# A change to a kernel

A Trainium2 kernel in raw Bass. Each change is traced through the code before it is run; then its result is given, and at the end why.

## The inputs

From the reference program:

~~~python
kernel_name = 'mk_early_fusion_d1_tok_img1024_r4_0dfabd'
~~~

The reference program's inputs, by name, type and shape:

~~~text
x: float32 [16, 3, 128, 128]
txt: float32 [16, 77, 256]
L0_tok_ln1_g: float32 [768]
L0_tok_ln1_b: float32 [768]
L0_tok_W: float32 [256, 768]
L0_tok_b: float32 [256]
L0_tok_ln2_g: float32 [256]
L0_tok_ln2_b: float32 [256]
L0_attn_wq: float32 [256, 256]
L0_attn_bq: float32 [256]
L0_attn_wk: float32 [256, 256]
L0_attn_bk: float32 [256]
L0_attn_wv: float32 [256, 256]
L0_attn_bv: float32 [256]
L0_attn_wp: float32 [256, 256]
L0_attn_bp: float32 [256]
L0_ffn_W1: float32 [8, 256, 512]
L0_ffn_b1: float32 [8, 512]
L0_ffn_W3: float32 [8, 256, 512]
L0_ffn_b3: float32 [8, 512]
L0_ffn_W2: float32 [8, 512, 256]
L0_ffn_b2: float32 [8, 256]
L0_ffn_Wg: float32 [256, 8]
L0_ffn_bg: float32 [8]
L0_ffn_Wf: float32 [256, 256]
L0_ffn_bf: float32 [256]
~~~

## The kernel

This version passes the check below. Parts that the changes do not touch are left out, as marked.

~~~python
import concourse.bass as bass
from concourse import mybir
from contextlib import ExitStack
from collections import namedtuple
import math
Step = namedtuple("Step", "j half quarter z x")
def early_fusion_block(nc, A, out):
    fp32 = mybir.dt.float32
    bf16 = mybir.dt.bfloat16
    fp16 = mybir.dt.float16
    ALU = mybir.AluOpType
    ACT = mybir.ActivationFunctionType
    AX = mybir.AxisListType
    P = 128
# ... lines 15 to 19 left out
    T = IMG + TXT
    TL = T - P
    N = B * T
    D = 256
    KD = D // P
    H, HD = 16, 16
    E, HID = 8, 512
    MH = HID // P
    NI = G
    NT = NI + (TXT + 7) // 8
# ... lines 30 to 35 left out
    QG = [(0, 0, 8), (0, 8, 8), (1, 0, 6), (1, 6, 5), (1, 11, 5), (2, 0, 16)]
    PART = [(0, IMG), (IMG, T - LAST), (T - LAST, T)]
    SROWS = 3 * HD
    TS = 160
    NS = 3
    WM = KD * HID
# ... lines 42 to 47 stand in the diff
        return P if i < NT - 1 else B * LAST
    def flat_cols(v, g):
        part, b0, n = g
        return v.rearrange("p (b t) -> p b t", t=T)[:, b0:b0 + n, PART[part][0]:PART[part][1]]
    def tile_cols(v, g):
        part, b0, n = g
# ... lines 54 to 77 left out
    with ctx:
        def sb(name, shape, dt=fp32):
            return ctx.enter_context(nc.sbuf_tensor(name, shape, dt))
        def sem(name):
            return ctx.enter_context(nc.semaphore(name))
        ident = sb("ident", [P, P])
# ... lines 84 to 88 left out
        tri = sb("tri", [P, E, E])
        ones = sb("ones", [P, P])
        onesb = sb("onesb", [P, P], bf16)
        before = sb("before", [P, P], bf16)
# ... lines 93 to 120 left out
        arena = sb("arena", [P, SQ + SK + H * P])
# ... lines 122 to 142 left out
        wp = sb("wp", [P, KD, D])
        wf = sb("wf", [P, KD, D])
        wg = sb("wg", [P, KD, E])
        st = sb("st", [P, NT, 3, 6])
        mv = sb("mv", [P, NT, 2])
        ve = sb("ve", [P, NT])
        sd = sb("sd", [P, NT])
        rstd = sb("rstd", [P, NT])
# ... lines 151 to 160 left out
        VW = 2 * H * (HD + 1)
        Vm_flat = sb("Vm", [P, NS * VW], fp16)
        Vm = Vm_flat[:, :].rearrange("p (z s h d) -> p z s h d", z=NS, s=2, h=H)
# ... lines 164 to 176 left out
        aT = xnT
        xn2 = arena[:, 0:NT * D].rearrange("p (t d) -> p t d", t=NT)
        x2hl = shared_c[:, :].bitcast(fp16).rearrange("p (t s d) -> p t s d", t=NT, s=2)
        X0 = NT * D
        ss = arena[:, X0:X0 + 2 * HID].rearrange("p (z n) -> p z n", z=2)
        x2f = arena[:, X0 + 2 * HID:X0 + 2 * HID + 2 * D].rearrange("p (z k n) -> p z k n", z=2, k=KD)
# ... lines 183 to 200 left out
        mt = arena[:, X0 + 2 * D:X0 + 4 * D].rearrange("p (z d) -> p z d", z=2)
        ot = arena[:, X0 + 4 * D:X0 + 6 * D].rearrange("p (z d) -> p z d", z=2)
        i32 = mybir.dt.int32
        E0, EW = X0 + 9 * D, NT * E
        def per_expert(k, dt=fp32):
            t = arena[:, E0 + k * EW:E0 + (k + 1) * EW]
# ... lines 207 to 217 stand in the diff
        tile_f = sb("tile_f", [P, 2, NT])
        tile_h = sb("tile_h", [P, 2, NT], fp16)
# ... lines 220 to 226 stand in the diff
        tbase = sb("tbase", [P, E])
        tend = sb("tend", [P, E])
        jge = attended[:, 0:NST * E].rearrange("p (j e) -> p j e", e=E)
        jcol = pl_words[:, 0:8 * NST].rearrange("p (r j) -> p r j", j=NST)
        src_i = sb("src_i", [P, NST], i32)
# ... lines 232 to 234 left out
        def bank(k, n=512):
            return ps[:, 512 * k:512 * k + n]
        s_ws = sem("wtok_in"); s_img = sem("image_in"); s_par = sem("params_in"); s_col = sem("columns_in"); s_row = sem("rows_in"); s_wt2 = sem("weights_in")
        s_txt = sem("text_in"); s_wf = sem("wf_in"); s_zero = sem("zeros_out"); s_vout = [sem("v_out0"), sem("v_out1")]; s_qkout = sem("qk_out")
        s_stack = [sem(f"stack_in{z}") for z in range(NS)]; s_mrow = [sem("mrow_in0"), sem("mrow_in1")]
        s_we = [sem("expert_w_in0"), sem("expert_w_in1")]; s_out = [sem("out_done0"), sem("out_done1")]
# ... lines 241 to 254 stand in the diff
        a_hi = sem("qk_hi"); a_vh = sem("v_hi"); a_ph = sem("exp_hi"); a_ex = sem("exp_done"); a_aT = sem("attnT_copied"); a_wh = sem("w_hi")
        a_x2 = sem("x2f_copied"); a_x2h = sem("x2_hi"); a_ge = sem("gate_exp"); a_xh = sem("x_hi"); a_t3 = sem("h3_copied")
        a_s = sem("silu_done"); a_sh = sem("s_hi"); a_b = sem("biases_copied"); a_m = sem("first_weighed"); a_fT = sem("mixT_copied")
        p_wt = sem("wT_done"); p_cr = sem("crow_done"); p_tT = sem("patchT_done"); p_emb = sem("embed_done")
        p_xT = sem("xnT_done"); p_v = sem("v_done"); p_qk = sem("qk_done"); p_S = sem("S_done"); p_St = sem("St_done")
        p_mT = sem("mT_done"); p_pv = sem("pv_done"); p_aT = sem("attnT_done"); p_pj = sem("proj_done")
        p_x2 = sem("x2T_done"); p_lg = sem("logits_done"); p_inv = sem("slots_inverted"); p_cnt = sem("counts_done")
        p_X = sem("xT_done"); p_H3 = sem("h3_done"); p_H1 = sem("h1_done"); p_T = sem("sT_done"); p_O = sem("y_done")
        p_b = sem("biasT_done"); p_bv = sem("bvWp_done"); p_fT = sem("mixT_done"); p_f = sem("final_done")
# ... lines 264 to 287 left out
        def _(sp):
            sp.dma_start(wtok[:, :, :], A["L0_tok_W"].rearrange("(m p) f -> p m f", p=P)).then_inc(s_ws, 16)
            for c in range(C):
                sp.dma_start(shared_a[:, 2048 * c:2048 * (c + 1)],
                             A["x"][:, c, :, :].rearrange("b (hh y) x -> b hh (y x)", y=PS)).then_inc(s_img, 16)
            sp.wait_ge(d_h0, 1)
            for j in range(NT - NI):
                i = NI + j
                sp.dma_start(h[0:tile_rows(i), i, :], A["txt"][:, 8 * j:min(8 * j + 8, TXT), :]).then_inc(s_txt, 16)
            for w, name in enumerate(("wq", "wk", "wv", "wp")):
                sp.dma_start(wqkv[:, w, :, :] if w < 3 else wp[:, :, :], A["L0_attn_" + name].rearrange("(k p) n -> p k n", p=P)).then_inc(s_wt2, 16)
            sp.dma_start(wg[:, :, :], A["L0_ffn_Wg"].rearrange("(k p) n -> p k n", p=P)).then_inc(s_wt2, 16)
            for n, i in enumerate(ORDER):
                sp.wait_ge(d_v, n + 1)
                sp.dma_start(dram_tile(v_dram, i), vt[0:tile_rows(i), n % 2, :, :, :].rearrange("p s h d -> p (s h d)")
                             ).then_inc(s_vout[n % 2], 16)
            sp.wait_ge(c_br, 4)
            sp.dma_start(zero_dram[:, :, :], Qs[SROWS:SROWS + 2, 0, :, 0:T]).then_inc(s_zero, 16)
            for w in range(4):
                sp.wait_ge(d_lo, len(QG) * (w + 1))
                for k in range(2):
                    sp.dma_start(qk_dram[w // 2, k, P * (w % 2):P * (w % 2) + P, :], qk[:, w, k, :]).then_inc(s_qkout, 16)
            sp.wait_ge(s_vout[0], 16 * (NT // 2))
            sp.wait_ge(s_vout[1], 16 * (NT // 2))
            sp.wait_ge(s_qkout, 16 * 8)
            sp.wait_ge(s_zero, 16)
            def load_stack(b):
                z = b % NS
                if b >= NS:
                    sp.wait_ge(p_St, 3 * (b - NS) + 3)
                    sp.dma_start(stack(Qs, b, slice(0, H), slice(0, T), SROWS, SROWS + 2), zero_dram[:, :, :]).then_inc(s_stack[z], 16)
                t0 = b * T
                for w, dst, parts in ((0, Qs, (0, 1, 0)), (1, Ks, (0, 0, 1))):
                    for r, s in enumerate(parts):
                        sp.dma_start(stack(dst, b, slice(0, H), slice(0, T), HD * r, HD * (r + 1)),
                                     qk_dram[w, s, :, t0:t0 + T].rearrange("(h d) t -> d h t", d=HD)
                                     ).then_inc(s_stack[z], 16)
                if b >= NS:
                    sp.wait_ge(p_pv, b - NS + 1)
                sp.dma_start(Vm[:, z, :, :, :].rearrange("p s h d -> p (s h d)"), v_dram[b, 0:P, :]).then_inc(s_stack[z], 16)
                sp.dma_start(Vl[:, z, :, :, :].rearrange("p s h d -> p (s h d)"), v_dram[b, P:T, :]).then_inc(s_stack[z], 16)
            def load_mrow(b):
                sp.wait_ge(d_mT, b + 1)
                sp.wait_ge(p_S, 3 * b + 3)
                sp.dma_start(stack(Qs, b, slice(0, H), slice(0, T), SROWS, SROWS + 2), mT[:, b % 2, :]).then_inc(s_mrow[b % 2], 16)
# ... lines 333 to 336 left out
            for b in range(B):
                if b + 1 < B:
                    load_mrow(b + 1)
                if b + NS < B:
                    load_stack(b + NS)
# ... lines 342 to 348 stand in the diff
            sp.wait_ge(s_y[0], 16 * ((NST + 1) // 2))
            sp.wait_ge(s_y[1], 16 * (NST // 2))
            for g, (t0, n) in enumerate(GG):
                full = n if t0 + n < NT else n - 1
                for k in range(2):
                    o = NP * k + P * t0
                    sp.dma_start(gy[k][:, t0:t0 + full, :], y_dram[o:o + P * full, :].rearrange("(t p) d -> p t d", p=P)
                                 ).then_inc(s_gy[g], 16)
                    if full < n:
                        o += P * full
                        sp.dma_start(gy[k][0:tile_rows(NT - 1), NT - 1, :], y_dram[o:o + tile_rows(NT - 1), :]).then_inc(s_gy[g], 16)
            for i in range(NT):
                sp.wait_ge(d_o, i + 1)
                sp.dma_start(dram_tile(out, i), ot[0:tile_rows(i), i % 2, :]).then_inc(s_out[i % 2], 16)
            sp.wait_ge(s_out[0], 16 * (NT // 2))
            sp.wait_ge(s_out[1], 16 * (NT // 2))
        @block.gpsimd
        def _(pool):
            nc.gpsimd.memset(ones[:, :], 1.0)
            nc.gpsimd.memset(ident[:, :], 0.0).then_inc(c_i0, 1)
            pool.wait_ge(c_i0, 1)
            nc.gpsimd.affine_select(out=ident[:, :], in_=ident[:, :], compare_op=ALU.not_equal, fill=1.0, base=0,
                                    pattern=[[-1, P]], channel_multiplier=1).then_inc(c_id, 1)
            for k, name in ((BP, "L0_attn_bp"), (BF, "L0_ffn_bf")):
                pool.dma_start(rows_h[:, k, :], A[name].rearrange("(o n) -> o n", o=1).to_broadcast([P, D])).then_inc(s_par, 16)
            pool.dma_start(bg_row[:, :], A["L0_ffn_bg"].rearrange("(o n) -> o n", o=1).to_broadcast([P, E])).then_inc(s_par, 16)
# ... lines 375 to 377 left out
            for t, v in ((identb, 0.0), (identh, 0.0), (mask_q, 0.0), (mask_k, 0.0), (mask_l, 0.0),
                         (onesb, 1.0), (before, 0.0), (jmask, 1.0), (qsel, 0.0), (bmask, 1.0), (brow, 0.0)):
                nc.gpsimd.memset(t[:, :], v)
            for t, v in ((tri, 1.0), (sel, 0.0), (qtmp, 0.0)):
# ... lines 382 to 413 left out
            nc.gpsimd.tensor_scalar(place[:, 0, :], jv[:, 0:NT], 1.0, 1.0, ALU.mult, ALU.add)
            nc.gpsimd.tensor_scalar(place[:, 1, :], jv[:, 0:NT], 1.0, 1.0 + NT, ALU.mult, ALU.add)
# ... lines 416 to 422 left out
            nc.gpsimd.tensor_copy(brow[0:E, :], braw[0:E, :]).then_inc(c_br, 1)
            pool.wait_ge(c_br, 1)
            nc.gpsimd.tensor_copy(brow[32:32 + E, :], braw[32:32 + E, :]).then_inc(c_br, 1)
            pool.wait_ge(c_br, 2)
            nc.gpsimd.tensor_tensor(brow[32:32 + E, :], braw[32:32 + E, :], brow[32:32 + E, :], ALU.subtract).then_inc(c_br, 1)
            pool.wait_ge(c_br, 3)
            pool.wait_ge(p_emb, NI)
            nc.gpsimd.memset(Qs, 0.0)
            nc.gpsimd.memset(Ks, 1.0).then_inc(c_br, 1)
            pool.wait_ge(d_xn, NT)
            pool.wait_ge(d_bp, 1)
            nc.gpsimd.tensor_tensor(h[:, :, :], h[:, :, :], rows_h[:, BP:BP + 1, :].to_broadcast([P, NT, D]), ALU.add).then_inc(c_hb, 1)
# ... lines 435 to 442 left out
            for u in range(6 * E):
                pool.wait_ge(a_wh, u + 1)
                o = WU * (u % 6)
                nc.gpsimd.tensor_tensor(wres[:, 1, u // 6, o:o + WU], stage[:, u % 2, :], wres[:, 0, u // 6, o:o + WU],
                                        ALU.subtract).then_inc(c_w, 1)
                if u + 2 < 6 * E:
                    pool.wait_ge(c_w, u + 1)
                    load_w(u + 2)
# ... lines 451 to 456 stand in the diff
                gather(j)
            pool.wait_ge(d_x2, NT)
            nc.gpsimd.tensor_tensor(h[:, :, :], h[:, :, :], rows_h[:, BF:BF + 1, :].to_broadcast([P, NT, D]), ALU.add).then_inc(c_hf, 1)
            for j in range(NST):
                if j + NX < NST:
# ... lines 462 to 467 left out
        def _(act):
            for w, name in enumerate(("L0_tok_ln1_g", "L0_tok_ln1_b")):
                act.dma_start(lnraw[2 * w:2 * w + 2, :], A[name].rearrange("(hf n) -> hf n", hf=2)).then_inc(s_col, 16)
            for w, name in enumerate(("L0_attn_bq", "L0_attn_bk", "L0_attn_bv")):
                act.dma_start(bqkv_raw[2 * w:2 * w + 2, :], A[name].rearrange("(m p) -> m p", p=P)).then_inc(s_col, 16)
            for k, name in ((BTOK, "L0_tok_b"), (G2, "L0_tok_ln2_g"), (B2, "L0_tok_ln2_b")):
                act.dma_start(rows[:, k, :], A[name].rearrange("(o n) -> o n", o=1).to_broadcast([P, D])).then_inc(s_row, 16)
# ... lines 475 to 479 left out
            for k, (lo, hi) in enumerate(((0, 2), (2, NI))):
                act.wait_ge(d_ve, k + 1)
                nc.scalar.activation(sd[:, lo:hi], ve[:, lo:hi], ACT.Sqrt).then_inc(a_sd, 1)
            for i in range(NI):
                if i == 3:
                    act.wait_ge(d_ve, 3)
                    nc.scalar.activation(sd[:, NI:NT], ve[:, NI:NT], ACT.Sqrt).then_inc(a_sd, 1)
# ... lines 487 to 490 left out
            def values_hi(n):
# ... lines 492 to 494 left out
                m = tile_rows(ORDER[n])
                nc.scalar.copy(vt[0:m, n % 2, 0, :, 0:HD], bank(6 + n % 2, D)[0:m, :].rearrange("p (h d) -> p h d", h=H)).then_inc(a_vh, 1)
            act.wait_ge(c_const, 1)
            for n, i in enumerate(ORDER):
                if n == 2:
                    act.wait_ge(d_ve, 4)
                    nc.scalar.activation(sd[:, 0:NI], ve[:, 0:NI], ACT.Sqrt).then_inc(a_sd, 1)
                if n == 6:
                    act.wait_ge(d_ve, 5)
                    nc.scalar.activation(sd[:, 0:NI], ve[:, 0:NI], ACT.Sqrt).then_inc(a_sd, 1)
                act.wait_ge(p_xT, n + 1)
                r = tile_rows(i)
# ... lines 507 to 516 left out
            def keep_attended(b):
                act.wait_ge(p_aT, b + 1)
                o = bank(7, KD * T).rearrange("p (k t) -> p k t", k=KD)
                nc.scalar.copy(tile_order(aT, b, 0), o[:, :, 0:IMG].rearrange("p k (hh w) -> p k hh w", w=G))
                nc.scalar.copy(tile_order(aT, b, 1), o[:, :, IMG:T - LAST].rearrange("p k (j t) -> p k j t", t=8))
                nc.scalar.copy(tile_order(aT, b, 2), o[:, :, T - LAST:T]).then_inc(a_aT, 1)
            for b in range(B):
                for hf in range(2):
                    act.wait_ge(p_St, 3 * b + hf + 1)
                    for q in range(2):
                        if 4 * b + 2 * hf >= 2:
                            act.wait_ge(d_pl, 5 * b + 2 * hf + q - 1 if hf else 5 * b - 2 + q)
# ... lines 529 to 536 left out
                if b:
                    act.wait_ge(d_pl, 5 * b)
# ... lines 539 to 541 left out
                act.wait_ge(a_ex, 5 * b + 5)
                nc.scalar.copy(plw[:, 0, :, :, :].rearrange("p k h q -> p (k h q)"), pl_words[:, :]).then_inc(a_ph, 1)
                if b:
                    keep_attended(b - 1)
                for u in range(3 * b, 3 * (b + 1)):
                    act.wait_ge(s_we[u % 2], 16 * (u // 2 + 1))
# ... lines 548 to 571 stand in the diff
                at_least(act, p_H1, t.j - 1)
                nc.scalar.copy(xt[:, t.z, :, :, :].rearrange("p s k n -> p (s k n)"), bank(3, D).bitcast(fp16)).then_inc(a_xh, 1)
            def expert(t):
                act.wait_ge(p_H3, t.j + 1)
                at_least(act, d_u, t.j)
                nc.scalar.copy(t3, bank(0)).then_inc(a_t3, 1)
# ... lines 578 to 587 left out
            def weigh_first(i):
# ... lines 589 to 591 left out
                m = tile_rows(i)
# ... lines 593 to 595 left out
            for i in range(NT):
# ... lines 597 to 599 left out
                m = tile_rows(i)
# ... lines 601 to 604 left out
        def _(dve):
            V = nc.vector
            steps = [0]
            def link(ins):
                steps[0] += 1
                ins.then_inc(d_, 1)
                dve.wait_ge(d_, steps[0])
            V.memset(h[:, NT - 1, :], 0.0).then_inc(d_h0, 1)
            dve.wait_ge(s_img, 16 * C)
            def patch_stats(lo, hi, wait):
# ... lines 615 to 621 left out
                V.tensor_scalar(ve[:, lo:hi], mv[:, lo:hi, 1], EPS, None, ALU.add).then_inc(d_ve, 1)
                dve.wait_ge(a_sd, wait)
                link(V.reciprocal(rstd[:, lo:hi], sd[:, lo:hi]))
            def patch_norm(i):
                if i >= 2:
                    dve.wait_ge(p_tT, i - 1)
                V.tensor_scalar(tokn[:, i % 2, :].rearrange("p (c y x) -> p c y x", c=C, y=PS),
                                img[:, :, :, PS * i:PS * (i + 1)],
                                mv[:, i, 0:1], rstd[:, i:i + 1], ALU.subtract, ALU.mult).then_inc(d_tok, 1)
# ... lines 631 to 634 left out
            def norm_begin(lo, hi):
                for i in range(lo, hi):
                    last = V.bn_aggr(mv[:, i, :], st[:, i, 0, :])
                link(last)
                V.tensor_scalar(ve[:, lo:hi], mv[:, lo:hi, 1], EPS, None, ALU.add).then_inc(d_ve, 1)
            def norm_end(lo, hi, wait):
                dve.wait_ge(a_sd, wait)
                link(V.reciprocal(rstd[:, lo:hi], sd[:, lo:hi]))
# ... lines 643 to 647 left out
            for f in range(FC):
                V.tensor_scalar(wTg[:, f, :], wT[:, f, :], ln1(f, 0), None, ALU.mult).then_inc(d_wg, 1)
                V.tensor_scalar(wTb[:, f, :], wT[:, f, :], ln1(f, 1), None, ALU.mult).then_inc(d_wg, 1)
# ... lines 651 to 666 left out
            def take_v(n):
                dve.wait_ge(a_vh, n + 1)
                m = tile_rows(ORDER[n])
                V.tensor_tensor(vt[0:m, n % 2, 1, :, 0:HD], bank(6 + n % 2, D)[0:m, :].rearrange("p (h d) -> p h d", h=H),
                                vt[0:m, n % 2, 0, :, 0:HD], ALU.subtract).then_inc(d_v, 1)
            def block_norm(n):
# ... lines 673 to 675 left out
                V.tensor_scalar(xn[:, n % 2, :], h[:, i, :], mv[:, i, 0:1], rstd[:, i:i + 1],
                                ALU.subtract, ALU.mult).then_inc(d_xn, 1)
            def image_norms(n):
# ... lines 679 to 687 left out
                if n in (2, 3):
                    V.tensor_tensor(h[:, half, :], h[:, half, :], rows[:, G2:G2 + 1, :].to_broadcast([P, NI // 2, D]), ALU.mult).then_inc(d_g, 1)
                if n in (4, 5):
                    dve.wait_ge(d_g, 2)
                    V.tensor_tensor(h[:, half, :], h[:, half, :], rows[:, B2:B2 + 1, :].to_broadcast([P, NI // 2, D]), ALU.add).then_inc(d_g, 1)
# ... lines 693 to 707 left out
            for u in range(4 * len(QG)):
                w, g = u // len(QG), QG[u % len(QG)]
                dve.wait_ge(a_hi, u + 1)
                V.scalar_tensor_tensor(out=flat_cols(qk[:, w, 1, :], g), in0=qk_bank(u), scalar=bqk[:, w:w + 1],
                                       in1=flat_cols(qk[:, w, 0, :], g), op0=ALU.add, op1=ALU.subtract).then_inc(d_lo, 1)
            dve.wait_ge(p_bv, 1)
            dve.wait_ge(s_par, 16 * NPAR)
            V.tensor_tensor(rows_h[:, BP, :], bank(6, D), rows_h[:, BP, :], ALU.add).then_inc(d_bp, 1)
            def maxima(b, part):
# ... lines 717 to 731 left out
                V.scalar_tensor_tensor(out=mall[:, :, 1, :], in0=mx[:, :, :], scalar=-1.0, in1=mall[:, :, 0, :],
                                       op0=ALU.mult, op1=ALU.subtract).then_inc(d_mc, 1)
# ... lines 734 to 736 left out
                V.tensor_copy(mT[:, b % 2, :], bank(5)[0:2 * H, 512 - T:512]).then_inc(d_mT, 1)
            def normalise(b):
# ... lines 739 to 745 left out
                V.tensor_tensor(at[:, :, :], main[:, :, 0:HD], rd[:, :].unsqueeze(2).to_broadcast([P, H, HD]), ALU.mult)
                for k in range(KD):
                    last = V.scalar_tensor_tensor(out=atl[0:QR, k, :].rearrange("p (h d) -> p h d", d=HD), in0=rest[:, k, :, 0:HD],
                                                  scalar=rdl[0:QR, k:k + 1],
                                                  in1=bmask[0:QR, :].unsqueeze(2).to_broadcast([QR, H // KD, HD]),
                                                  op0=ALU.mult, op1=ALU.mult)
                last.then_inc(d_at, 1)
            def exp_lo(b, u):
                dve.wait_ge(a_ph, 5 * b + u + 1)
                if u < 4:
                    hs = slice(HQ * u, HQ * (u + 1))
                    V.tensor_tensor(pw[:, 1, hs, :].rearrange("p h q -> p (h q)"), pm[u % 2],
                                    pw[:, 0, hs, :].rearrange("p h q -> p (h q)"), ALU.subtract).then_inc(d_pl, 1)
                else:
                    V.tensor_tensor(plw[:, 1, :, :, :].rearrange("p k h q -> p (k h q)"), pl_words[:, :],
                                    plw[:, 0, :, :, :].rearrange("p k h q -> p (k h q)"), ALU.subtract).then_inc(d_pl, 1)
            dve.wait_ge(c_const, 1)
            link(V.reduce_sum(qsel2[:, :], qtmp[:, :, :].rearrange("p h q -> p q h"), AX.X))
            for part in range(3):
                maxima(0, part)
            for b in range(B):
# ... lines 767 to 772 left out
                exp_lo(b, 0)
                exp_lo(b, 1)
                if b + 1 < B:
                    maxima(b + 1, 2)
                for u in range(2, 5):
# ... lines 778 to 797 stand in the diff
                dve.wait_ge(p_lg, t1)
                link(V.tensor_tensor(ln, bank(4 + g % 2, n * E).rearrange("p (t e) -> p t e", e=E),
# ... lines 800 to 824 stand in the diff
            link(V.tensor_tensor(before_e, tiles_of[:, :].unsqueeze(1).to_broadcast([P, E, E]),
                                 tri[:, :, :].rearrange("p a b -> p b a"), ALU.mult))
            link(V.reduce_sum(tbase[:, :], before_e, AX.X))
            link(V.tensor_tensor(tend[:, :], tbase[:, :], tiles_of[:, :], ALU.add))
            link(V.tensor_scalar(tbase[:, :], tbase[:, :], float(P), None, ALU.mult))
            link(V.tensor_tensor(slots[:, :, :], bank(6, NT * E).rearrange("p (t e) -> p t e", e=E),
                                 tbase[:, :].unsqueeze(1).to_broadcast([P, NT, E]), ALU.add))
            for k in range(2):
                last = V.scalar_tensor_tensor(out=pick[:, k, :, :], in0=rk[:, :, :], scalar=float(k), in1=slots[:, :, :],
                                              op0=ALU.is_equal, op1=ALU.mult)
            link(last)
            link(V.reduce_sum(slot_f[:, :, :], pick[:, :, :, :], AX.X))
            link(V.tensor_copy(slot_i[:, :, :], slot_f[:, :, :]))
            link(V.tensor_scalar(slot_i[:, :, :], slot_i[:, :, :], 7, None, ALU.logical_shift_right))
            V.tensor_copy(tile_h[:, :, :], slot_i[:, :, :])
            link(V.tensor_copy(tile_f[:, :, :], slot_i[:, :, :]))
            link(V.scalar_tensor_tensor(out=slot_f[:, :, :], in0=tile_f[:, :, :], scalar=-float(P), in1=slot_f[:, :, :],
                                        op0=ALU.mult, op1=ALU.add))
            M = 2 * NT
            th = tile_h[:, :, :].rearrange("p k t -> p (k t)").unsqueeze(2).to_broadcast([P, M, NST])
            dve.wait_ge(p_x2, NT)
            link(V.tensor_tensor(tile_of[:, :, 1, :], th, jh[:, :].unsqueeze(1).to_broadcast([P, M, NST]), ALU.is_equal))
            V.tensor_tensor(tile_of[:, :, 0, :], tile_of[:, :, 1, :],
                            place[:, :, :].rearrange("p k t -> p (k t)").unsqueeze(2).to_broadcast([P, M, NST]), ALU.mult
                            ).then_inc(d_, 1)
            steps[0] += 1
            dve.wait_ge(d_, steps[0])
            V.tensor_scalar(tile_of[:, :, 1, :], tile_of[:, :, 1, :], pv, None, ALU.mult).then_inc(d_oh, 1)
            for m in range(M):
                V.tensor_scalar(pos_of[:, m, :], posv[:, :], slot_f[:, m // NT, m % NT:m % NT + 1], None, ALU.is_equal).then_inc(d_oh, 1)
            one = slice(0, 1)
            link(V.tensor_tensor(jge[one, :, :], jv[one, :].unsqueeze(2).to_broadcast([1, NST, E]),
                                 tend[one, :].unsqueeze(1).to_broadcast([1, NST, E]), ALU.is_ge))
            link(V.reduce_sum(jcol[one, 7, :], jge[one, :, :], AX.X))
            V.tensor_scalar(tab[:, :], jcol[one, 7, :], float(E - 1), None, ALU.min).then_inc(d_tab, 1)
            for k in range(2):
                last = V.scalar_tensor_tensor(out=pick[:, k, :, :], in0=rk[:, :, :], scalar=float(k), in1=lg[:, :, :],
                                              op0=ALU.is_equal, op1=ALU.mult)
            link(last)
            link(V.reduce_sum(gate[:, :, :], pick[:, :, :, :], AX.X))
# ... lines 865 to 867 left out
            V.scalar_tensor_tensor(out=jcol[:, 1, :], in0=jcol[:, 0, :], scalar=float(P), in1=part, op0=ALU.mult, op1=ALU.add)
            V.tensor_scalar(jcol[:, 2, :], jcol[:, 0, :], float(NT + 1), -float(NP), ALU.is_ge, ALU.mult)
            link(V.scalar_tensor_tensor(out=jcol[:, 3, :], in0=jcol[:, 0, :], scalar=1.0, in1=empty, op0=ALU.is_lt, op1=ALU.mult))
            V.tensor_tensor(jcol[:, 4, :], jcol[:, 1, :], jcol[:, 2, :], ALU.add)
            link(V.tensor_tensor(jcol[:, 5, :], jcol[:, 1, :], jcol[:, 3, :], ALU.add))
            V.tensor_scalar(src_i[:, :], jcol[:, 4, :], -float(P), 0.0, ALU.add, ALU.max)
            V.tensor_scalar(dst_i[:, :], jcol[:, 5, :], -float(P), None, ALU.add).then_inc(d_xi, 1)
            def split_s(t):
                dve.wait_ge(a_sh, t.j + 1)
                at_least(dve, p_T, t.j - 1)
                V.tensor_tensor(sl[:, t.z, :], ss[:, t.z, :], sh[:, t.z, :], ALU.subtract).then_inc(d_sl, 1)
# ... lines 879 to 886 left out
            def expert(t):
# ... lines 888 to 892 left out
                V.tensor_tensor(uu, bank(1), t3, ALU.mult).then_inc(d_u, 1)
# ... lines 894 to 900 left out
            def finish(i):
# ... lines 902 to 905 left out
                V.tensor_tensor(ot[0:m, i % 2, :], bank(2 + i % 2, D)[0:m, :], h[0:m, i, :], ALU.add).then_inc(d_o, 1)
            def weigh_second(i):
                m = tile_rows(i)
                dve.wait_ge(a_m, i + 1)
                V.scalar_tensor_tensor(out=mt[0:m, i % 2, :], in0=gy[1][0:m, i, :], scalar=gate[0:m, 1, i:i + 1],
                                       in1=mt[0:m, i % 2, :], op0=ALU.mult, op1=ALU.add).then_inc(d_mt, 1)
# ... lines 912 to 918 left out
        def _(pe):
            mm = nc.tensor.matmul
            tr = nc.tensor.transpose
# ... lines 922 to 1001 left out
            def scores(b, part):
# ... lines 1003 to 1011 left out
                if part < 2:
                    for q in range(2):
                        for j in range(4):
                            hd = 8 * part + 4 * q + j
                            mm(bank(q)[:, P * j:P * (j + 1)], stack(Qs, b, hd, slice(0, P)), stack(Ks, b, hd, slice(0, P)),
                               start=(j == 0), stop=False)
                        last = mm(bank(q), identb[:, :], mask_q[:, :].unsqueeze(1).to_broadcast([P, 4, P]), start=False, stop=True)
                    last.then_inc(p_S, 1)
                    return
                for g, (s0, sn) in enumerate(((0, 3), (3, 1))):
                    for j in range(4):
                        o = ps[32 * j:32 * j + 32, 512 * g:512 * g + sn * T]
                        for s in range(sn):
                            hd = 4 * (s0 + s) + j
                            mm(o[:, T * s:T * (s + 1)], stack(Qs, b, hd, slice(P, P + 32)),
                               stack(Ks, b, hd, slice(0, T)), start=(s == 0), stop=False, tile_position=(0, 32 * j))
                        last = mm(o.rearrange("p (s t) -> p s t", t=T)[:, :, P:T], identb[0:32, 0:32],
                                  mask_l[:, P:T].unsqueeze(1).to_broadcast([32, sn, TL]), start=False, stop=True,
                                  tile_position=(0, 32 * j))
                last.then_inc(p_S, 1)
            def shifted(b, part):
# ... lines 1033 to 1036 left out
                if part < 2:
                    for q in range(2):
                        for j in range(4):
                            hd = 8 * part + 4 * q + j
                            mm(bank(2 + q)[:, P * j:P * (j + 1)], stack(Ks, b, hd, slice(0, P)), stack(Qs, b, hd, slice(0, P)),
                               start=(j == 0), stop=False)
                        last = mm(bank(2 + q), identb[:, :], mask_k[:, :].unsqueeze(1).to_broadcast([P, 4, P]), start=False, stop=True)
                    last.then_inc(p_St, 1)
                    return
                for hd in range(H):
                    mm(bank(4)[:, TL * hd:TL * (hd + 1)], stack(Ks, b, hd, slice(0, P)), stack(Qs, b, hd, slice(P, T)),
                       start=(hd == 0), stop=(hd == H - 1))
                o = ps[0:TL, 2048 + H * TL:2048 + 2 * H * TL]
                for hd in range(H):
                    mm(o[:, TL * hd:TL * (hd + 1)], stack(Ks, b, hd, slice(P, T)), stack(Qs, b, hd, slice(P, T)),
                       start=(hd == 0), stop=False)
                last = mm(o, identb[0:TL, 0:TL], mask_k[0:TL, 0:TL].unsqueeze(1).to_broadcast([TL, H, TL]), start=False, stop=True)
                last.then_inc(p_St, 1)
            def maxrows(b):
                pe.wait_ge(d_mc, b + 1)
                if b >= 2:
                    pe.wait_ge(d_at, b - 1)
                o = bank(5)[0:2 * H, 512 - T:512]
                mm(o[:, 0:P], mall[:, 0, :, :].rearrange("p s h -> p (s h)"), identh[:, :], start=True, stop=True)
# ... lines 1061 to 1077 stand in the diff
                    for x, y in terms:
                        mm(o, plw[:, x, 0, hs, :].rearrange("p h q -> p (h q)"),
                           Vm[:, z, y, hs, :].rearrange("p h d -> p (h d)"), start=(x + y == 0), stop=False)
                        last = mm(o, plw[0:TL, x, 1, hs, :].rearrange("p h q -> p (h q)"),
                                  Vl[:, z, y, hs, :].rearrange("p h d -> p (h d)"), start=False, stop=(x == 1))
                last.then_inc(p_pv, 1)
            def attended(b):
                pe.wait_ge(d_at, b + 1)
# ... lines 1086 to 1088 left out
                for k in range(KD):
                    tr(o[:, k, 0:P], at[:, :, :].rearrange("p h d -> p (h d)")[:, P * k:P * (k + 1)], ident[:, :])
                    last = mm(o[:, k, P:T], atl[0:QR, k, :], qsel2[0:QR, :], start=True, stop=True)
# ... lines 1092 to 1105 left out
                shifted(b, 1)
                if b + 1 < B:
                    scores(b + 1, 2)
                shifted(b, 2)
                if b + 1 < B:
                    maxrows(b + 1)
# ... lines 1112 to 1158 stand in the diff
                last = mm(bank(1, 2 * NST), pos_of[0:m, i, :], tile_of[0:m, i, :, :].rearrange("p v j -> p (v j)"), start=(i == 0),
                          stop=(i == 2 * NT - 1))
            last.then_inc(p_inv, 1)
            def transpose_x(t):
                pe.wait_ge(s_xg[t.x], t.quarter * 16 + 16)
                for c in range(2 * KD):
                    last = tr(bank(3, D).bitcast(fp16)[:, P * c:P * (c + 1)], xg[:, t.x, P * c:P * (c + 1)], identh[:, :])
                last.then_inc(p_X, 1)
            def hidden(o, e, w, z, done):
                mm(o, sel[:, bass.ds(e, 1), :].rearrange("p e n -> p (e n)"), brow[:, HID * w:HID * (w + 1)], start=True, stop=False)
                for k in range(KD):
                    c = KD * HID * w + HID * k
                    for x, s in ((0, 0), (0, 1), (1, 0)):
                        last = mm(o, xt[:, z, x, k, :], wres[:, s, bass.ds(e, 1), c:c + HID].rearrange("p e n -> p (e n)"),
                                  start=False, stop=(k == KD - 1 and x == 1))
                last.then_inc(done, 1)
            def transpose_s(t):
                pe.wait_ge(d_sl, t.j + 1)
                at_least(pe, d_sT, t.j)
                for s, src in enumerate((sh, sl)):
                    for m in range(MH):
                        o = P * (MH * s + m)
                        last = tr(bank(2).bitcast(fp16)[:, o:o + P], src[:, t.z, P * m:P * (m + 1)], identh[:, :])
                last.then_inc(p_T, 1)
            def expert_out(t, e):
# ... lines 1184 to 1186 left out
                mm(o, sel[:, bass.ds(e, 1), :].rearrange("p e n -> p (e n)"), brow[:, 2 * HID:2 * HID + D], start=True, stop=False)
                for m in range(MH):
                    c = 2 * KD * HID + D * m
                    for x, s in ((0, 0), (0, 1), (1, 0)):
                        last = mm(o, sT[:, t.z, x, m, :], wres[:, s, bass.ds(e, 1), c:c + D].rearrange("p e n -> p (e n)"),
# ... lines 1192 to 1196 left out
            def expert(t):
                if is_step(t, 0, NST - 4) or (not isinstance(t.j, int) and t.x == 3):
                    held["this"] = expert_of(t)
                    held["last"] = None if is_step(t, 0) else expert_of(shifted_step(t, -1))
                e, last_e = held["this"], held["last"]
# ... lines 1202 to 1215 left out
            pe.wait_ge(c_w, 6 * E)
            pe.wait_ge(d_tab, 1)
# ... lines 1218 to 1261 left out
~~~

## The check

Each version is built for the chip and then run in the instruction-level simulator with its race detector on. The run must end, and the outputs must be finite and agree with the reference within bounds. A version can fail by a data race, a semaphore race, a deadlock, NaN or inf, wrong values, a read of memory that it has not written, or a refusal by the build. The simulator fills memory that was never written with NaN and refuses most reads of bytes that still belong to an earlier tile. The race detector takes semaphore waits and drains, with what follows from them, as order. Queue order serves between TensorE's matmuls and transposes, except in the row-tile case below; on another engine it does not order a compute instruction's write after an earlier compute instruction's read, whatever the distance. It also counts as data races, when nothing orders them, two engines on one PSUM bank and 32-partition quadrant, reads included; two matmuls from different row tiles of one tiling mode into one bank and quadrant; and two Pool instructions in which different Q7 cores both read or both write the same 16 partitions, the cores being counted from each operand's start partition. A wait on an engine's compute instruction covers its earlier compute instructions. Most reads of SBUF or PSUM bytes last written under another tensor's name are refused, padding included.

## Change 1, to the kernel above

~~~diff
--- before.py
+++ after.py
@@ -42,6 +42,7 @@
     WE = 2 * KD * HID + MH * D
     NST = (2 * N + E * (P - 1)) // P
     GG = [(0, 6), (6, 6), (12, 6)]
+    GR = [(0, 12), (12, 6)]
     QR = H // KD * TL
     ORDER = list(range(NI, NT)) + list(range(NI))
     def tile_rows(i):
@@ -207,11 +208,10 @@
             return (t if dt == fp32 else t.bitcast(dt)[:, 0:EW]).rearrange("p (t e) -> p t e", e=E)
         lg, rk = per_expert(0), per_expert(1)
         chosen = per_expert(2, bf16)
-        tally = per_expert(3, bf16)
         slots = per_expert(4)
         gs = sb("gs", [P, NT])
-        CW = 6 * E * E
-        cmp1, cmp2 = (Vm_flat[:, CW * k:CW * (k + 1)].bitcast(bf16).rearrange("p (t a b) -> p t a b", t=6, a=E) for k in range(2))
+        CW = GR[0][1] * E * E
+        cmp1, cmp2 = (Vm_flat[:, CW * k:CW * (k + 1)].bitcast(bf16).rearrange("p (t a b) -> p t a b", b=E, a=E) for k in range(2))
         pick = arena[:, E0 + 5 * EW:E0 + 7 * EW].rearrange("p (k t e) -> p k t e", k=2, t=NT)
         slot_f = sb("slot_f", [P, 2, NT])
         slot_i = sb("slot_i", [P, 2, NT], i32)
@@ -220,7 +220,7 @@
         place = sb("place", [P, 2, NT], fp16)
         jh = sb("jh", [P, NST], fp16)
         gate = sb("gate", [P, 2, NT])
-        more = Vm_flat[:, 2 * CW:2 * CW + E * NT].bitcast(bf16).rearrange("p (e t) -> p e t", e=E)
+        more = per_expert(3, bf16).rearrange("p t e -> p (t e)").rearrange("p (e t) -> p e t", e=E)
         tiles_of = sb("tiles_of", [P, E])
         before_e = pick[:, 0, 0:E, :]
         zero_dram = nc.dram_tensor("zero_scratch", (2, H, T), fp16, kind="Internal").ap()
@@ -241,14 +241,13 @@
         s_x2 = sem("x2_out"); s_xg = [sem(f"xg_in{z}") for z in range(NX)]; s_y = [sem("y_out0"), sem("y_out1")]
         s_gy = [sem(f"outputs_in{g}") for g in range(3)]
         c_const = sem("consts_ready"); c_id = sem("ident_ready"); c_i0 = sem("consts_step"); c_hb = sem("h_plus_bp"); c_hf = sem("h_plus_bf")
-        c_w = sem("w_split"); c_br = sem("brow_step")
+        c_w = sem("w_split"); c_x2l = sem("x2_lo"); c_br = sem("brow_step")
         d_ = sem("vector_steps"); d_h0 = sem("h_tail_zeroed")
         d_ve = sem("var_ready"); d_wg = sem("wT_scaled"); d_crow = sem("crow_ready")
         d_tok = sem("patch_normed"); d_emb = sem("embed_taken"); d_xn = sem("xn_ready"); d_v = sem("v_ready")
         d_lo = sem("qk_lo"); d_pl = sem("exp_lo"); d_bp = sem("bp_ready"); d_g = sem("image_scaled"); d_mx = sem("max_taken"); d_mc = sem("max_rows_split")
-        d_mT = sem("mT_ready"); d_at = sem("attn_normed"); d_pr = sem("proj_added"); d_x2 = sem("xn2_ready")
-        d_lg = sem("logits_shifted"); d_ch = sem("choice_ready"); d_x2l = sem("x2_lo")
-        d_tab = sem("table_ready"); d_oh = sem("pairs_marked"); d_xi = sem("rows_known")
+        d_mT = sem("mT_ready"); d_at = sem("attn_normed"); d_pr = sem("residual_measured"); d_r = sem("residual_added"); d_x2 = sem("xn2_ready")
+        d_lg = sem("logits_shifted"); d_ch = sem("choice_ready");         d_tab = sem("table_ready"); d_oh = sem("pairs_marked"); d_xi = sem("rows_known")
         d_u = sem("u_ready"); d_sl = sem("s_lo"); d_sT = sem("sT_copied"); d_y = sem("y_ready")
         d_mt = sem("mixed_ready"); d_o = sem("o_ready")
         a_wt = sem("wT_copied"); a_sd = sem("std_ready"); a_tT = sem("patchT_copied"); a_xT = sem("xnT_copied")
@@ -342,7 +341,7 @@
             sp.wait_ge(d_pl, 5 * B)
             sp.dma_start(wf[:, :, :], A["L0_ffn_Wf"].rearrange("(k p) n -> p k n", p=P)).then_inc(s_wf, 16)
             for g, (t0, n) in enumerate(GG):
-                sp.wait_ge(d_x2l, g + 1)
+                sp.wait_ge(c_x2l, g + 1)
                 sp.dma_start(x2_dram[P * t0:P * (t0 + n), :].rearrange("(t p) n -> p t n", p=P),
                              x2hl[:, t0:t0 + n, :, :].rearrange("p t s d -> p t (s d)")).then_inc(s_x2, 16)
             sp.wait_ge(d_y, NST)
@@ -451,6 +450,10 @@
             def gather(j):
                 pool.indirect_dma_start(out=xg[:, j % NX, :], out_offset=None, in_=x2_dram[:, :],
                                         in_offset=bass.IndirectOffsetOnAxis(ap=src_i[:, j:j + 1], axis=0)).then_inc(s_xg[j % NX], 16)
+            for g, (t0, n) in enumerate(GG):
+                pool.wait_ge(a_x2h, g + 1)
+                nc.gpsimd.tensor_tensor(x2hl[:, t0:t0 + n, 1, :], xn2[:, t0:t0 + n, :], x2hl[:, t0:t0 + n, 0, :], ALU.subtract
+                                        ).then_inc(c_x2l, 1)
             pool.wait_ge(s_x2, 16 * len(GG))
             pool.wait_ge(d_xi, 1)
             for j in range(NX):
@@ -548,24 +551,30 @@
                     o = WU * (u % 6)
                     nc.scalar.copy(wres[:, 0, u // 6, o:o + WU], stage[:, u % 2, :]).then_inc(a_wh, 1)
             keep_attended(B - 1)
-            act.wait_ge(d_ve, 6)
-            nc.scalar.activation(sd[:, :], ve[:, :], ACT.Sqrt).then_inc(a_sd, 1)
+            def norm_root(g):
+                t0, n = GG[g]
+                act.wait_ge(d_ve, 6 + g)
+                nc.scalar.activation(sd[:, t0:t0 + n], ve[:, t0:t0 + n], ACT.Sqrt).then_inc(a_sd, 1)
+            norm_root(0)
+            norm_root(1)
             for i in range(NT):
+                if i == 6:
+                    norm_root(2)
                 act.wait_ge(p_x2, i + 1)
                 if i >= 2:
                     act.wait_ge(p_lg, i - 1)
                 nc.scalar.copy(x2f[:, i % 2, :, :].rearrange("p k n -> p (k n)"), bank(2 + i % 2, D)).then_inc(a_x2, 1)
-                if i % 6 == 3:
+                if i % 6 == 5:
                     t0, n = GG[i // 6]
                     act.wait_ge(d_x2, t0 + n)
+                    act.wait_ge(p_pj, NT)
                     nc.scalar.copy(x2hl[:, t0:t0 + n, 0, :], xn2[:, t0:t0 + n, :]).then_inc(a_x2h, 1)
-                if i % 6 == 1 and i > 6:
-                    g = i // 6 - 1
-                    act.wait_ge(d_lg, g + 1)
-                    t0, n = GG[g]
+                if i == 14:
+                    act.wait_ge(d_lg, 1)
+                    t0, n = GR[0]
                     nc.scalar.activation(lg[:, t0:t0 + n, :], lg[:, t0:t0 + n, :], ACT.Exp).then_inc(a_ge, 1)
-            act.wait_ge(d_lg, len(GG))
-            t0, n = GG[-1]
+            act.wait_ge(d_lg, 2)
+            t0, n = GR[1]
             nc.scalar.activation(lg[:, t0:t0 + n, :], lg[:, t0:t0 + n, :], ACT.Exp).then_inc(a_ge, 1)
             def take_x(t):
                 act.wait_ge(p_X, t.j + 1)
@@ -778,20 +787,24 @@
                     exp_lo(b, u)
             normalise(B - 1)
             dve.wait_ge(c_hb, 1)
-            for i in range(NT):
-                dve.wait_ge(p_pj, i + 1)
-                r = tile_rows(i)
-                link(V.tensor_tensor(h[0:r, i, :], bank(i % 2, D)[0:r, :], h[0:r, i, :], ALU.add))
+            def residual_stats(i):
+                dve.wait_ge(d_r, i + 1)
                 V.bn_stats(st[:, i, 0, :], h[:, i, :]).then_inc(d_pr, 1)
-            dve.wait_ge(d_pr, NT)
-            norm_begin(0, NT)
-            norm_end(0, NT, 6)
-            for i in range(NT):
-                V.tensor_scalar(xn2[:, i, :], h[:, i, :], mv[:, i, 0:1], rstd[:, i:i + 1],
-                                ALU.subtract, ALU.mult).then_inc(d_x2, 1)
-            V.memset(tally[:, 0, :], 0.0).then_inc(d_, 1)
-            steps[0] += 1
             for g, (t0, n) in enumerate(GG):
+                for i in range(t0, t0 + n):
+                    dve.wait_ge(p_pj, i + 1)
+                    m = tile_rows(i)
+                    V.tensor_tensor(h[0:m, i, :], bank(i % 2, D)[0:m, :], h[0:m, i, :], ALU.add).then_inc(d_r, 1)
+                    if i > t0:
+                        residual_stats(i - 1)
+                residual_stats(t0 + n - 1)
+                dve.wait_ge(d_pr, t0 + n)
+                norm_begin(t0, t0 + n)
+                norm_end(t0, t0 + n, 6 + g)
+                for i in range(t0, t0 + n):
+                    V.tensor_scalar(xn2[:, i, :], h[:, i, :], mv[:, i, 0:1], rstd[:, i:i + 1],
+                                    ALU.subtract, ALU.mult).then_inc(d_x2, 1)
+            for g, (t0, n) in enumerate(GR):
                 t1 = t0 + n
                 ln = lg[:, t0:t1, :]
                 gn = gs[:, t0:t1]
@@ -800,25 +813,21 @@
                                      bg_row[:, :].unsqueeze(1).to_broadcast([P, n, E]), ALU.add))
                 link(V.reduce_max(gn, ln, AX.X))
                 V.tensor_tensor(ln, ln, gn.unsqueeze(2).to_broadcast([P, n, E]), ALU.subtract).then_inc(d_lg, 1)
-                dve.wait_ge(a_x2h, g + 1)
-                V.tensor_tensor(x2hl[:, t0:t1, 1, :], xn2[:, t0:t1, :], x2hl[:, t0:t1, 0, :], ALU.subtract).then_inc(d_x2l, 1)
                 dve.wait_ge(a_ge, g + 1)
                 link(V.reduce_sum(gn, ln, AX.X))
                 link(V.reciprocal(gn, gn))
                 link(V.tensor_tensor(ln, ln, gn.unsqueeze(2).to_broadcast([P, n, E]), ALU.mult))
                 this = ln.unsqueeze(3).to_broadcast([P, n, E, E])
                 other = ln.unsqueeze(2).to_broadcast([P, n, E, E])
-                V.tensor_tensor(cmp1[:, :, :, :], other, this, ALU.is_gt)
-                link(V.tensor_tensor(cmp2[:, :, :, :], other, this, ALU.is_equal))
-                link(V.tensor_tensor(cmp2[:, :, :, :], cmp2[:, :, :, :], tri[:, :, :].unsqueeze(1).to_broadcast([P, n, E, E]), ALU.mult))
-                link(V.tensor_tensor(cmp1[:, :, :, :], cmp1[:, :, :, :], cmp2[:, :, :, :], ALU.add))
-                link(V.reduce_sum(rk[:, t0:t1, :], cmp1[:, :, :, :], AX.X))
-                link(V.tensor_scalar(chosen[:, t0:t1, :], rk[:, t0:t1, :], 2.0, None, ALU.is_lt))
-                for i in range(t0 + 1, min(t1 + 1, NT)):
-                    link(V.tensor_tensor(tally[:, i, :], tally[:, i - 1, :], chosen[:, i - 1, :], ALU.add))
-                dve.nop().then_inc(d_ch, 1)
+                c1, c2 = cmp1[:, 0:n, :, :], cmp2[:, 0:n, :, :]
+                V.tensor_tensor(c1, other, this, ALU.is_gt)
+                link(V.tensor_tensor(c2, other, this, ALU.is_equal))
+                link(V.tensor_tensor(c2, c2, tri[:, :, :].unsqueeze(1).to_broadcast([P, n, E, E]), ALU.mult))
+                link(V.tensor_tensor(c1, c1, c2, ALU.add))
+                link(V.reduce_sum(rk[:, t0:t1, :], c1, AX.X))
+                V.tensor_scalar(chosen[:, t0:t1, :], rk[:, t0:t1, :], 2.0, None, ALU.is_lt).then_inc(d_ch, 1)
             dve.wait_ge(p_cnt, 1)
-            counts = bank(0, E)
+            counts = bank(6, (NT + 1) * E)[:, NT * E:]
             link(V.tensor_tensor(more[:, :, :], counts.unsqueeze(2).to_broadcast([P, E, NT]),
                                  tv.unsqueeze(1).to_broadcast([P, E, NT]), ALU.is_gt))
             link(V.reduce_sum(tiles_of[:, :], more[:, :, :], AX.X))
@@ -1061,17 +1070,19 @@
                 mm(o[:, P:T], mall[:, 1, :, :].rearrange("p s h -> p (s h)"), qsel[:, :], start=True, stop=True).then_inc(p_mT, 1)
             def weigh(b):
                 z = b % NS
-                pe.wait_ge(d_pl, 5 * b + 5)
                 if b:
                     pe.wait_ge(d_at, b)
                 pe.wait_ge(d_mT, min(b + 2, B))
                 main = bank(5, H * (HD + 1)).rearrange("p (h d) -> p h d", h=H)
                 terms = ((0, 0), (0, 1), (1, 0))
                 for hd in range(H):
+                    if hd % (H // 2) == 0:
+                        pe.wait_ge(d_pl, 5 * b + 2 + 2 * (hd // (H // 2)))
                     for x, y in terms:
                         mm(main[:, hd, :], pw[:, x, hd, :], Vm[:, z, y, hd, :], start=(hd == 0 and x + y == 0),
                            stop=(hd == H - 1 and x == 1))
                 HK = H // KD
+                pe.wait_ge(d_pl, 5 * b + 5)
                 for k in range(KD):
                     o = bank(6)[0:QR, HK * (HD + 1) * k:HK * (HD + 1) * (k + 1)]
                     hs = slice(HK * k, HK * (k + 1))
@@ -1112,47 +1123,54 @@
             weigh(B - 1)
             attended(B - 1)
             pe.wait_ge(a_aT, B)
-            for i in range(NT):
+            def project(i):
                 if i >= 2:
-                    pe.wait_ge(d_pr, i - 1)
-                r = tile_rows(i)
+                    pe.wait_ge(d_r, i - 1)
+                m = tile_rows(i)
                 for k in range(KD):
-                    last = mm(bank(i % 2, D)[0:r, :], aT[:, k, P * i:P * i + r], wp[:, k, :], start=(k == 0),
+                    last = mm(bank(i % 2, D)[0:m, :], aT[:, k, P * i:P * i + m], wp[:, k, :], start=(k == 0),
                               stop=(k == KD - 1))
                 last.then_inc(p_pj, 1)
             def logits(i):
                 pe.wait_ge(a_x2, i + 1)
-                g = i // 6
+                g = i // GR[0][1]
+                c = E * (i - GR[g][0])
                 for k in range(KD):
-                    last = mm(bank(4 + g % 2)[:, E * (i % 6):E * (i % 6) + E], x2f[:, i % 2, k, :], wg[:, k, :], start=(k == 0),
+                    last = mm(bank(4 + g)[:, c:c + E], x2f[:, i % 2, k, :], wg[:, k, :], start=(k == 0),
                               stop=(k == KD - 1))
                 last.then_inc(p_lg, 1)
             def rows_of(g):
+                pe.wait_ge(d_ch, g + 1)
+                o = bank(6, (NT + 1) * E).rearrange("p (t e) -> p t e", e=E)
+                t0, n = GR[g]
+                for i in range(t0, t0 + n):
+                    m = tile_rows(i)
+                    mm(o[:, i, :], before[0:m, :], chosen[0:m, i, :], start=(i == 0), stop=False)
+                    last = mm(o[:, i + 1:NT + 1, :], onesb[0:m, :], chosen[0:m, i, :].unsqueeze(1).to_broadcast([m, NT - i, E]),
+                              start=False, stop=(i == NT - 1))
+                if g == len(GR) - 1:
+                    last.then_inc(p_cnt, 1)
+            def norm_logits(g):
                 t0, n = GG[g]
-                pe.wait_ge(d_ch, g + 1)
-                o = bank(6, NT * E).rearrange("p (t e) -> p t e", e=E)[:, t0:t0 + n, :]
-                full = n if t0 + n < NT else n - 1
-                mm(o, onesb[:, :], tally[:, t0:t0 + n, :], start=(g == 0), stop=False)
-                last = mm(o[:, 0:full, :], before[:, :], chosen[:, t0:t0 + full, :], start=False, stop=False)
-                if full < n:
-                    m = tile_rows(NT - 1)
-                    last = mm(o[:, full, :], before[0:m, :], chosen[0:m, NT - 1, :], start=False, stop=True)
-            for i in range(NT):
-                pe.wait_ge(d_x2, i + 1)
-                if i >= 2:
-                    pe.wait_ge(a_x2, i - 1)
-                for k in range(KD):
-                    last = tr(bank(2 + i % 2)[:, P * k:P * (k + 1)], xn2[:, i, P * k:P * (k + 1)], ident[:, :])
-                last.then_inc(p_x2, 1)
-                if i:
-                    logits(i - 1)
-                if i % 6 == 5 and i > 6:
-                    rows_of(i // 6 - 1)
+                for i in range(t0, t0 + n):
+                    pe.wait_ge(d_x2, i + 1)
+                    if i >= 2:
+                        pe.wait_ge(a_x2, i - 1)
+                    for k in range(KD):
+                        last = tr(bank(2 + i % 2)[:, P * k:P * (k + 1)], xn2[:, i, P * k:P * (k + 1)], ident[:, :])
+                    last.then_inc(p_x2, 1)
+                    if i:
+                        logits(i - 1)
+            for i in range(GG[2][0]):
+                project(i)
+            norm_logits(0)
+            for i in range(GG[2][0], NT):
+                project(i)
+            norm_logits(1)
+            norm_logits(2)
             logits(NT - 1)
-            rows_of(len(GG) - 1)
-            m = tile_rows(NT - 1)
-            mm(bank(0, E), onesb[:, :], tally[:, NT - 1, :], start=True, stop=False)
-            mm(bank(0, E), onesb[0:m, :], chosen[0:m, NT - 1, :], start=False, stop=True).then_inc(p_cnt, 1)
+            rows_of(0)
+            rows_of(1)
             for i in range(2 * NT):
                 pe.wait_ge(d_oh, i + 2)
                 m = tile_rows(i % NT)
~~~

### Trace

1. Hunks in order.
- Constants: `GR = [(0, 12), (12, 6)]` added.
- Buffers: `tally` dropped; `CW` becomes 12\*64 = 768, so `cmp1`/`cmp2` grow in `Vm_flat`; `more` moves to `per_expert(3, bf16)`.
- Semaphores: `d_x2l` replaced by `c_x2l`; `d_r` added.
- SP: the x2 store waits on `c_x2l`.
- Pool: three subtractions write the low half of `x2hl`.
- ScalarE: `norm_root(g)` in three parts, `x2hl` high copies at i = 5, 11, 17 behind `p_pj` NT, the first Exp at i = 14.
- VectorE: residual and norm per GG group; router in two GR groups; no low half; counts from bank 6.
- TensorE: `weigh` waits in parts; projections interleaved with transposes; logits in banks 4 and 5; ranks and counts in bank 6.

2. Sizes. The tile loop gives NT = 18 (GG sums to 18), E = 8. VW = 2\*16\*17 = 544, so `Vm_flat` has 3\*544 = 1632 fp16. Two CW are 1536, which fits. The old `more` offset would now start at 1536 and need 144, over the end by 48; it has moved. `per_expert(3)` has 144 words, and `more` takes 144 bf16 of them. `tally` has no remaining printed user. `more` is written by `is_gt` before `reduce_sum` reads it, in the same tensor `arena`.

3. Are `cmp1`/`cmp2` written while `Vm` is still read? The last reader is `weigh(B - 1)`; the projections follow it on TensorE and VectorE waits `p_pj` long before the router. Between groups, c1 is rewritten at g = 1 after `link(V.reduce_sum(rk..., c1))`, and c2 after the linked add. Closed.

4. `weigh`. `exp_lo(b,u)` fills heads 4u..4u+3. Heads 0..7 need u = 0, 1, hence `d_pl` 5b+2; at hd = 8 the wait is 5b+2+2 = 5b+4, covering u = 2, 3; `plw` follows the 5b+5 wait. The high halves precede through `a_ph`, which VectorE awaited. Bank 5 is still guarded by `d_at` b and `d_mT`. Closed.

5. Counters into the norm. ScalarE's Sqrts gave `a_sd` 2, then 3, 4, 5; `norm_root` gives 6, 7, 8, and VectorE waits 6+g. `d_ve` similarly stands at 5 before, and ScalarE waits 6+g. Both match.

6. Does the new interleaving deadlock? TensorE projects 0..11, each from i = 2 on needing `d_r` i-1, which VectorE's add supplies.
- VectorE group 0 needs `p_pj` 6, then `a_sd` 6 from `norm_root(0)`; group 1 needs `p_pj` 12 and `a_sd` 7. ScalarE issues both roots before its loop.
- `norm_logits(0)`: i = 5 needs `d_x2` 6 and `a_x2` 4; ScalarE's copies 0..5 need `p_lg` up to 4, which is logits(3), issued at i = 4.
- At i = 5 ScalarE then waits `p_pj` 18. TensorE's next work is projections 12..17, needing `d_r` up to 16; VectorE's adds of group 2 need only `p_pj`, and group 1's `a_sd` 7 is already given. So `p_pj` reaches 18.
- At i = 6 `norm_root(2)` needs `d_ve` 8, posted after the group 2 stats, which need nothing more from ScalarE.
- `p_lg` 5 for i = 6 is logits(4), issued in `norm_logits(0)`.
- At i = 14 ScalarE waits `d_lg` 1; VectorE needs `p_lg` 12, logits(11), issued in `norm_logits(2)` at i = 12 with `a_x2` 12. ScalarE has passed 11.
- For g = 1, `p_lg` 18 needs `a_x2` 18, issued before the final `d_lg` 2 wait.
No cycle.

7. Same-engine hazards on VectorE. Add i posts `d_r` i+1; `residual_stats(i)` waits it before reading `h`. `d_pr` t0+n precedes `bn_aggr`; `link(last)` precedes the read of `mv`; the reciprocal is linked before `xn2` uses `rstd`. Overwriting older `rstd` and `mv` follows many own-engine waits. `sd` columns rewritten by ScalarE follow `d_ve`, whose wait covers earlier VectorE reads.

8. Early `xn2` writes, with projections 12..17 unfinished. `arena` held `Qs`, `Ks` and earlier attention data; the first `xn2` write follows `p_pj` 6, hence all of `weigh` and `a_aT` B. `aT = xnT`, whose definition is left out; the added `p_pj` NT wait before `x2hl` in `shared_c` fits a sharing there, of about N\*KD words. Nothing printed puts it in `arena`.

9. Pool's low half. ScalarE waits `d_x2` t0+n and `p_pj` NT, copies, posts `a_x2h`; Pool waits g+1, subtracts fp32 and fp16 SBUF operands into fp16, as `wres` already does; no PSUM, which the Trainium skill's GPSIMD page forbids. Operands start at partition 0. SP waits `c_x2l` g+1, which carries the high copy too; gathers wait `s_x2`. Pool's earlier loop needs `a_wh` 48, all posted in ScalarE's batch loop, so it arrives. Later writers of `xn2` bytes come after the gather, hence after Pool's reads.

10. PSUM. Projections use banks 0/1, with `d_r` i-1 freeing bank i%2. Transposes use 2/3, with `a_x2` i-1. Logits i = 0..11 go to bank 4 columns 8i, i = 12..17 to bank 5; VectorE reads bank 4+g%2 after `p_lg` 12 or 18, when writes there are finished. Each logits group closes before the next `start` in that bank, so the cleared bits hurt nothing.

11. Bank 6: 19\*8 = 152 columns. i = 0: `start=True` on columns 0..7, all 128 partitions, clears the bank's bits as the Trainium skill's PSUM page states; the ones matmul overwrites columns 8..151. i = 1: `before` adds to tile 1, ones add to tiles 2..18. i = 17: the m partial rows add to tiles 17 and 18. Tile i thus holds all earlier tiles' totals plus the in-tile prefix, as `tally` did; tile 18 is the total. VectorE reads only after `p_cnt`, on the last matmul of g = 1. Bank 6's earlier reader, `normalise`, precedes through `d_at`. Each `chosen` write posts `d_ch`, awaited as g+1.

12. Semaphores: one net new, each incremented by one engine. The riskiest new access is the `x2hl` high copy while projections may read `aT`; `act.wait_ge(p_pj, NT)` closes it, and step 6 shows that wait is met. No fault is found; the forecast is a pass, with the hidden aliases as the remaining doubt.

Verdict before the run: it passes the check (chance of passing: 86 in 100).

### Result

The version failed with a data race.

~~~text
RaceCondition: Single-core race (core 0)
WRITE(arena) without proper synchronization with prior op READ(arena) which is Pool instruction #166, but this WRITE is only synchronized with Pool instructions through #161.
Prior Instruction I-696 :  PL TensorTensor wait:S[x2_hi]>=2 out=[dt.float16@shared_c_set+3328:[[9216, 128], [512, 6], [1, 256]]] in=[dt.float32@arena_set+1536:[[9344, 128], [1, 1536]], dt.float16@shared_c_set+3072:[[9216, 128], [512, 6], [1, 256]]] op=AluOpType.subtract  update:S[x2_lo]++1
Current Instruction I-3214 : DVE TensorTensor wait:S[x2T_done]>=18 out=[dt.float16@arena_set+4651:[[18688, 128], [86, 36], [1, 43]]] in=[dt.float16@tile_h_set:[[36, 128], [1, 36], [0, 43]], dt.float16@jh_set:[[43, 128], [0, 36], [1, 43]]] op=AluOpType.is_equal  update:S[vector_steps]++1
~~~

## Trying a fix

The prior op is Pool's new `x2hl` subtraction for g = 1 (`x2_hi` >= 2), reading fp32 words 1536 to 3071 of `arena`, `xn2` tiles 6 to 11. The current op is VectorE's `is_equal` into `tile_of[:, :, 1, :]`: from fp16 element 4651 its 36 runs of 43, step 86, end before 7704, so words 2325 to 3851, tiles 9 to 15. Group 2 is thus exposed too, and likely `pos_of` over lower tiles. Step 9's claim that later writers follow the gather is false. `dve.wait_ge(p_x2, NT)` covers TensorE's reads, not Pool's; the low half used to be VectorE's own, and moving it to Pool removed that order. VectorE needs `c_x2l` at `len(GG)`. Beside the `p_x2` wait it covers both buffers' writes and delays nothing before them.

~~~diff
--- before.py
+++ after.py
@@ -853,4 +853,5 @@
             th = tile_h[:, :, :].rearrange("p k t -> p (k t)").unsqueeze(2).to_broadcast([P, M, NST])
             dve.wait_ge(p_x2, NT)
+            dve.wait_ge(c_x2l, len(GG))
             link(V.tensor_tensor(tile_of[:, :, 1, :], th, jh[:, :].unsqueeze(1).to_broadcast([P, M, NST]), ALU.is_equal))
             V.tensor_tensor(tile_of[:, :, 0, :], tile_of[:, :, 1, :],
~~~

`c_x2l` at 3 follows all three Pool subtractions and, through `a_x2h`, ScalarE's high copies, so every later VectorE write over `xn2` is ordered. Pool posts the 3 before its `d_xi` wait, and ScalarE's third high copy precedes the second Exp that VectorE has already awaited, so no cycle appears. No buffer or semaphore is added. The remaining doubt is a second alias in `shared_c` or `arena` that the first race hid. Chance of passing: 88 in 100.

The patched version passed the check.

The pass bears out the race between Pool's `xn2` reads and VectorE's marker writes and its cure; the patched version was not run on a chip. The order is real, and the change stays whole: Pool keeps the low half. Given up is any overlap of those subtractions with VectorE's work from the `tile_of` writes on. The try calls it only likely that `pos_of` lies over lower tiles: its place stands in left-out lines, and no run tested it alone.

## Why change 1 failed

The check gives no order between a read on Pool and a later write on VectorE unless a wait, or what follows from one, supplies it. Before the change VectorE subtracted the low half itself, with linked steps between that read and the `tile_of` writes. ScalarE's high copies are still covered, through `a_ge`. A chip can be harmed: the Trainium skill's architecture page calls unsynchronised access by independent engines a real hazard. A late Pool would subtract from marker bits (not run).

The trace in hindsight. Step 9 listed and checked no later writer before its last sentence placed them all after the gather. The dependency runs the other way: the gathers wait `d_xi`, which VectorE posts after it has written `tile_of`, so the gathers cannot hold that write back.

The printed hint is `dve.wait_ge(p_x2, NT)` directly before the `tile_of` writes. `p_x2` counts the transposes that read `xn2`. A VectorE wait on it at that place suggests that the bytes are about to be reused. Asking who else now reads `xn2` leads to Pool's new instruction, and no `c_x2l` wait stands in VectorE's printed code.

Step 1 recorded the removed low-half line, but no step asked which later VectorE writes had relied on that reader being on the same engine. Step 12 therefore named the `x2hl` high copy as the riskiest access, which its `p_pj` wait does cover. The counts in steps 2 to 6 and 11 hold.

To carry over. When a read moves to another engine, find every later write over the bytes it reads, reused space included, and check that each such writer is ordered after the new reader by a wait or a drain, or by what follows from one. A wait that covers the other readers of those bytes marks where to look.
